# Chunked tanh recurrence with seam checks, followed by a quantised feed-forward network

A Trainium2 kernel in raw Bass, and a series of changes to it. Each change is traced through the code, then its result is given.

The recurrence is cut into 64 chunks of 32 steps that run side by side in 128 columns; PE multiplies, ACT applies tanh, the vector engine forms differences, and all three correct the first 12 steps through `error`, `fixed` and PSUM banks 4 to 7. Seam differences are counted into `redo_flag`; when it is raised, `repair` reruns the steps and `first_again` remakes the first 14 tiles of the first turn. Eight turns of first products go through PSUM, ACT keeps most of the scaled tiles in `keep`, and the vector engine reduces them to a common scale. In the second layer the vector engine and ACT write quantised hidden tiles into an eight-slot ring that PE reads for four output tiles per group. The engines are ordered by counting semaphores only, such as `acc_ready`, `acc_kept`, `own_ready` and `hq_used`.

## The inputs

The reference program's inputs, by name, type and shape:

~~~text
x: float32 [2, 2048, 512]
cond_1024: float32 [2, 512]
L0_cond_Wx: float32 [512, 512]
L0_cond_Wh: float32 [512, 512]
L0_cond_b: float32 [512]
L0_ffn_w1: float32 [2048, 512]
L0_ffn_b1: float32 [2048]
L0_ffn_w2: float32 [512, 2048]
L0_ffn_b2: float32 [512]
~~~

## The kernel

This version passes the check below. Parts that the changes do not touch are left out, as marked.

~~~python
from contextlib import ExitStack
import concourse.bass as bass
from concourse import mybir
ALU = mybir.AluOpType
ACT = mybir.ActivationFunctionType
F32 = mybir.dt.float32
BF16 = mybir.dt.bfloat16
F16 = mybir.dt.float16
U16 = mybir.dt.uint16
I16 = mybir.dt.int16
I32 = mybir.dt.int32
AX_X = mybir.AxisListType.X
AX_XY = mybir.AxisListType.XY
AX_XYZ = mybir.AxisListType.XYZ
P = 128
BATCH, T, D, F = 2, 2048, 512, 2048
KT = D // P
FT = F // P
COLS = P
CHUNKS = COLS // BATCH
STEPS = T // CHUNKS
SEAM = COLS - BATCH
GUESS = 20
FIXED = 12
assert FIXED % 4 == 0 and STEPS % 2 == 0
F16_BOUND = 60000.0
LEFT_OUT = 2.0 ** -11
WH_SCALE = 256.0
SEAM_TOL = 2.0 ** -17
GTOK = 512
NTOK = BATCH * T
GROUPS = NTOK // GTOK
SLOTS_PER_GROUP = GTOK // COLS
FIRST_GROUP = (STEPS - GUESS) // SLOTS_PER_GROUP
assert FIRST_GROUP * SLOTS_PER_GROUP == STEPS - GUESS == FIXED
X_ORDER = tuple((i + FIRST_GROUP) % GROUPS for i in range(GROUPS))
HALF = GTOK // 2
SUM_BANK, CROSS_BANK = 2, 3
GUESS_FROM = 15
def chain_bank(i):
    return (i + 1) % 2
def guess_of(n):
    step = STEPS - GUESS + (n - GUESS_FROM) // 2
    return step if n >= GUESS_FROM and (n - GUESS_FROM) % 2 == 0 and step < STEPS else None
KEPT, SPILL = 4, 3
LAST = 4
HELD = (8, 9, 10, 11)
PLACE = {0: 0, 1: 1, 2: 2, 3: 3, 5: 0, 6: 1, 7: 2}
SPILLED = (5, 6, 7)
TURNS = (1, 5, 6, 7, 3, 0, 2, LAST)
TOKENS = (5, 3, 6, 4, 7, 0, 1, 2)
def tokens(g):
    return TOKENS[g]
STORED_AT = {1: 1, 5: 0, 6: 3, 7: 0, 3: 3, 0: 0, 2: 2}
Q_SLOT = {5: 5, 6: 4, 7: 7, 3: 0, 0: 1, 2: 2, LAST: 6}
AHEAD = 2
assert GROUPS == KEPT + SPILL + 1
QUARTERS = 4
PAIRS = FT // 2
LAST_TURN = GROUPS - 1
UNCHECKED = 14
UNCHECKED_KEPT = 10
FIRST_BANK = (0, 1, 2, 3, 0, 1, 6, 4, 5, 2, 3, 0, 1, 6, 4, 5)
SCALE_ROW_BANK, SCALE_BANK = 0, 1
ROW_BANK, COUNT_BANK = 7, 7
BESIDE_FIX = {5: (0, 3), 6: (3, 6), 7: (6, 9), 8: (9, 12), 9: (12, 15), 10: (15, 16),
              11: (16, 19), 12: (19, 22)}
def holder_of(i):
    before = [e for e in range(i) if FIRST_BANK[e] == FIRST_BANK[i]]
    return before[-1] if before else None
def first_tile(i):
    return (i + 2) % FT
ACC_RING = 4
LATE = HELD[0]
SCALED_PAIRS = (GROUPS - 1) * PAIRS + LATE // 2
EPS = 1e-8
ROUND = 1.5 * 2.0 ** 23
ACT_MAX = 255.0
W_MIN, W_MAX = -128.0, 127.0
LOWEST = -1.0e30
BITS_UNIT = 2.0 ** -24
HQ_RING = 8
OWN = (0, 4, 8, 12)
Y_RING = KT
TOGETHER = 3
IDLE_START = 7
IDLE_HIDDEN = (4, 1, 3)
IDLE_BANK = 7
SPARE_BANK, HIDDEN_BANK = 4, 5
SEAM_LINKS = 4
def rnn_ffn_program(nc, xT, h0T, wx, wh, bT, w1, b1T, w2, b2T, ident, yT):
    with ExitStack() as ctx:
        def sb(name, shape, dt):
            return ctx.enter_context(nc.sbuf_tensor(name, shape, dt))
        def sem(name):
            return ctx.enter_context(nc.semaphore(name))
# ... lines 97 to 99 left out
        def part(at, words, dtype=F32):
            area = arena[:, at:at + words]
            return area if dtype == F32 else area.bitcast(dtype)
# ... lines 103 to 126 left out
        def error_of(t):
            return error_first if t == 0 else error[:, t % 2]
# ... lines 129 to 157 left out
        def last_at(f):
            return f if f < HELD[0] else f - len(HELD)
        def last_pair(f):
            return last_keep[:, last_at(f):last_at(f) + 2, :]
        spill = nc.dram_tensor("spill", (SPILL, P, keep_words), F32, kind="Internal").ap()
# ... lines 163 to 201 left out
        bank = ctx.enter_context(nc.psum_tensor("bank", [P, 8, 512], F32))
# ... lines 203 to 271 left out
        spilled = [sem(f"spilled{n}") for n in range(QUARTERS)]
        fetched = [sem(f"fetched{n}") for n in range(QUARTERS)]
        hid_ready = sem("hid_ready")
        hid_turned = sem("hid_turned")
        hid_row = sem("hid_row")
        hid_spread = sem("hid_spread")
        sums_scale_ready = sem("sums_scale_ready")
        scales1_ready = sem("scales1_ready")
        scales2_ready = sem("scales2_ready")
        relu_ready = sem("relu_ready")
        own_rounded = sem("own_rounded")
        own_ready = sem("own_ready")
        hq_used = sem("hq_used")
        y_acc = sem("y_acc")
        y_half = sem("y_half")
        y_ready = sem("y_ready")
        xb_landed = [sem(f"xb_landed{k}") for k in range(KT)]
        xb_begun = sem("xb_begun")
        xb_ready = sem("xb_ready")
        y_stored = [sem(f"y_stored{k}") for k in range(KT)]
        xT_v = xT.rearrange("(k p) (g t) -> g p k t", p=P, t=GTOK)
        yT_v = yT.rearrange("(k p) (g t) -> g k p t", p=P, t=GTOK)
        xTk_v = xT.rearrange("(k p) (g t) -> g k p t", p=P, t=GTOK)
        w1_v = w1.rearrange("(i a p) d -> i p a d", a=4, p=P)
        w2_v = w2.rearrange("(i p) f -> i p f", p=P)
        def seams_flag(engine):
            return engine.value_load(redo_flag[:, 0:1], min_val=0, max_val=P)
        def redo_wanted(engine):
            return engine.value_load(redo_flag[:, 1:2], min_val=0, max_val=P)
        def while_seams_differ(engine, redo, repair, then):
            with engine.If(redo != 0):
                with engine.Fori(1, CHUNKS) as r:
                    again = seams_flag(engine)
                    with engine.If(again != 0):
                        repair(r)
                then()
        def wx_part(c, r):
            return wx_sb[:, 2 * c:2 * c + 2, r * HALF:(r + 1) * HALF]
        def x_part(i, c, t):
            return x_in[:, X_ORDER[i], 2 * c:2 * c + 2, t * HALF:(t + 1) * HALF]
# ... lines 312 to 320 left out
        def xw_part(i, r, t):
            first = X_ORDER[i] * SLOTS_PER_GROUP + t * (SLOTS_PER_GROUP // 2)
            return xw[:, first:first + SLOTS_PER_GROUP // 2, 2 * r:2 * r + 2, :]
        block = ctx.enter_context(nc.Block())
        @block.sync
        def _(sp):
# ... lines 327 to 331 left out
            def load_x(i, par, first=False):
                if not first:
                    sp.wait_ge(x_landed[par], (i - 2) * 8 if par == 0 else (i - 1) * 8)
                nc.sync.dma_start(x_in[:, X_ORDER[i]], xT_v[X_ORDER[i]]).then_inc(x_landed[par], 16)
            def load_w(g, par, piece):
                sp.wait_ge(w_in_free, g + 1)
                nc.sync.dma_start(*piece).then_inc(w_landed[par], 16)
            def w1_piece(i, par):
                return w_in[:, par, :].rearrange("p (a d) -> p a d", a=4), w1_v[i]
# ... lines 341 to 375 left out
            def fetch(s, quarters):
                sp.wait_ge(relu_ready, (s + 1) * (PAIRS - len(OWN)))
                sp.wait_ge(own_ready, (s + 1) * len(OWN))
                for n in quarters:
                    sp.wait_ge(spilled[n], 16 * SPILL)
# ... lines 381 to 385 left out
            def store(g):
                for d in range(KT):
                    sp.wait_ge(y_ready, Y_RING + g * KT + d + 1)
                    nc.sync.dma_start(yT_v[tokens(g), d], xb[:, d]).then_inc(y_stored[d], 16)
            def load_again(g):
                for d in range(KT):
                    sp.wait_ge(y_stored[d], g * 16)
                    nc.sync.dma_start(xb[:, d], xTk_v[tokens(g), d]).then_inc(xb_landed[d], 16)
# ... lines 394 to 406 left out
        def _(pool):
            nc.gpsimd.dma_start(states[:, 0, :, 0:BATCH], h0T).then_inc(h0_in, 16)
            nc.gpsimd.dma_start(b1_sb[:, :], b1T).then_inc(b12_in, 16)
            nc.gpsimd.dma_start(b2_sb[:, :], b2T).then_inc(b12_in, 16)
            nc.gpsimd.memset(ones[:, :], 1.0).then_inc(ones_set, 1)
            nc.gpsimd.memset(ones_col[:, :], 1.0).then_inc(ones_set, 1)
            def x_sums(i):
                pool.wait_ge(x_landed[i % 2], i * 8 + 8 * (i % 2))
                if i == GROUPS - 2:
                    pool.wait_ge(xw_acc, KT)
                elif i > 2:
                    pool.wait_ge(product[4], i - 2)
                if i == GROUPS - 1:
                    pool.wait_ge(product[3], 1)
                done = 4 * (i - 1)
                nc.gpsimd.tensor_tensor(x_sum(i, 1), x_part(i, 0, 1), x_part(i, 0, 0),
                                        ALU.subtract).then_inc(x_sums_ready, 1)
                pool.wait_ge(x_sums_ready, done + 1)
                nc.gpsimd.tensor_tensor(x_sum(i, 3), x_part(i, 1, 1), x_part(i, 0, 1),
                                        ALU.subtract).then_inc(x_sums_ready, 1)
                nc.gpsimd.tensor_tensor(x_sum(i, 2), x_part(i, 1, 1), x_sum(i, 1),
                                        ALU.subtract).then_inc(x_sums_ready, 1)
                pool.wait_ge(x_sums_ready, done + 3)
                nc.gpsimd.tensor_tensor(x_sum(i, 4), x_part(i, 1, 0), x_sum(i, 2),
                                        ALU.subtract).then_inc(x_sums_ready, 1)
            for i in range(1, GROUPS):
                x_sums(i)
            pool.wait_ge(scales2_ready, 1)
            with pool.Fori(0, GROUPS) as g:
                for d in range(KT):
                    pool.wait_ge(xb_landed[d], g * 16 + 16)
                    pool.sem_inc(xb_begun, 1)
                    nc.gpsimd.tensor_scalar(xb[:, d], xb[:, d], bq2[:, d:d + 1], None,
                                            ALU.add).then_inc(xb_ready, 1)
        @block.tensor
        def _(pe):
# ... lines 443 to 446 left out
            def idle_products(n, at, weights, source):
                for _ in range(n):
                    nc.tensor.matmul(bank[:, at, :], weights, source, start=True, stop=True)
# ... lines 450 to 468 left out
            def guess_bank(s, j):
                return bank[:, 4 + 2 * (s % 2) + j // 2, (j % 2) * COLS:(j % 2) * COLS + SEAM]
# ... lines 471 to 504 left out
            def fix_step(t):
                def add(j, k):
                    at = 4 + 2 * (t % 2) + j // 2
                    first = (j % 2) * COLS
                    return nc.tensor.matmul(bank[:, at, first + BATCH:first + COLS],
                                            wh_high[:, k, j * P:(j + 1) * P],
                                            error_of(t - 1)[:, k, 0:SEAM], start=False,
                                            stop=(k == KT - 1), skip_group_check=True)
                pe.wait_ge(fixed_laid, t)
                pe.wait_ge(error_ready, 2 * t - 1)
                for j, k in ((0, 0), (1, 0), (0, 1), (1, 1), (2, 0), (3, 0)):
                    add(j, k)
                pe.wait_ge(error_ready, 2 * t)
                for j, k in ((0, 2), (0, 3), (1, 2), (1, 3)):
                    mm = add(j, k)
                mm.then_inc(fixed_z, 1)
                for j, k in ((2, 1), (2, 2), (2, 3), (3, 1), (3, 2), (3, 3)):
                    mm = add(j, k)
                mm.then_inc(fixed_z, 1)
# ... lines 524 to 598 left out
            def turn_stat(n, at):
                pe.wait_ge(stat_ready, n + 1)
                nc.tensor.transpose(bank[0:1, at, 0:P], stat[:, :], id32[:, :]).then_inc(stat_turned, 1)
# ... lines 602 to 605 left out
            def count_seams(n, width):
                pe.wait_ge(seams_judged, n + 1)
                nc.tensor.matmul(bank[0:1, COUNT_BANK, 0:width], ones_col[:, :], seam_over[:, 0:width],
                                 start=True, stop=True).then_inc(seams_counted, 1)
# ... lines 610 to 616 left out
            def keep_going(n, at=IDLE_BANK):
                idle_products(n, at, w1t[:, 0, 0:P], w1t[:, 0, 0:GTOK])
# ... lines 619 to 622 left out
            def first_product(f, k, states_in, at):
                return nc.tensor.matmul(bank[:, at, :], w1t[:, k, f * P:(f + 1) * P],
                                        states_in[:, k, :], start=(k == 0), stop=(k == KT - 1))
            def unchecked_product(n, made):
                i, k = n // KT, n % KT
                mm = first_product(first_tile(i), k, q_first, FIRST_BANK[i])
                if i % 2 == 1 and k == KT - 1:
                    mm.then_inc(made, 1)
            def wait_tile_kept(i):
                if i % 2 == 0:
                    pe.wait_ge(first_kept, i // 2 + 1)
                else:
                    pe.wait_ge(acc_kept, ACC_RING + i // 2 + 1)
            def unchecked_products(first, end):
                for n in range(first, end):
                    if n < KT:
                        pe.wait_ge(q_ready, n + 1)
                    if n % KT == 0 and holder_of(n // KT) is not None:
                        wait_tile_kept(holder_of(n // KT))
                    unchecked_product(n, acc_ready)
            fix_step(1)
            turn_stat(0, SCALE_ROW_BANK)
            fix_step(2)
            spread_guess()
            for t in range(3, FIXED + 1):
                fix_step(t)
                if t in BESIDE_FIX:
                    unchecked_products(*BESIDE_FIX[t])
            unchecked_products(BESIDE_FIX[FIXED][1], 6 * KT)
            pe.wait_ge(fixed_ready, 2 * (FIXED - 1))
            unchecked_products(6 * KT, 7 * KT)
            pe.wait_ge(fixed_ready, 2 * FIXED)
            unchecked_products(7 * KT, 9 * KT)
            turn_stat(1, ROW_BANK)
            unchecked_products(9 * KT, 12 * KT)
            count_seams(0, 4)
            unchecked_products(12 * KT, UNCHECKED * KT)
            def first_pair(states_in, pair, last=False):
                for f in (2 * pair, 2 * pair + 1):
                    for k in range(KT):
                        mm = first_product(f, k, states_in, f % 8)
                    if last and f == FT - 2:
                        mm.then_inc(half_ready, 1)
                mm.then_inc(acc_ready, 1)
            def first_products(turn, states_in, last=False):
                for pair in range(PAIRS):
                    pe.wait_ge(acc_kept, turn * PAIRS + pair + 1)
                    first_pair(states_in, pair, last=last)
            pe.wait_ge(flag_ready, 1)
            def repair(r):
                pe.wait_ge(acc_kept, ACC_RING + UNCHECKED_KEPT // 2)
                pe.wait_ge(seams_moved, r)
                pe.sem_inc(repair_begun, 1)
                main_pass(r * STEPS)
                turn_stat(r + 1, ROW_BANK)
                count_seams(r, 2)
                pe.wait_ge(flag_ready, r + 1)
                pe.sem_inc(flag_seen, 1)
            def first_again():
                pe.wait_ge(row_known, 1)
                nc.tensor.matmul(bank[:, SCALE_BANK, 0:1], ones[:, :], stat_row[:, :], start=True,
                                 stop=True).then_inc(row_spread, 1)
                pe.wait_ge(q_again, KT)
                for n in range(UNCHECKED * KT):
                    if n % KT == 0 and holder_of(n // KT) is not None:
                        pe.wait_ge(kept_again, holder_of(n // KT) // 2 + 1)
                    unchecked_product(n, made_again)
                pe.wait_ge(kept_again, UNCHECKED_KEPT // 2)
            while_seams_differ(pe, redo_wanted(pe), repair, first_again)
            unchecked_products(UNCHECKED * KT, FT * KT)
            pe.wait_ge(q_ready, 1 + KT)
            for pair in range(PAIRS):
                if pair < 4:
                    for at in (2 * pair, 2 * pair + 1):
                        if at in FIRST_BANK:
                            wait_tile_kept(max(i for i in range(FT) if FIRST_BANK[i] == at))
                else:
                    pe.wait_ge(acc_kept, PAIRS + pair + 1)
                first_pair(q[:, Q_SLOT[TURNS[1]]], pair)
            for turn in range(2, 4):
                pe.wait_ge(q_ready, turn + KT)
                first_products(turn, q[:, Q_SLOT[TURNS[turn]]])
            with pe.Fori(4, GROUPS - 1) as turn:
                pe.wait_ge(q_ready, turn + KT)
                first_products(turn, q[:, turn - 4])
            pe.wait_ge(q_ready, LAST_TURN + KT)
            first_products(LAST_TURN, q[:, Q_SLOT[LAST]], last=True)
            all_kept = ACC_RING + GROUPS * PAIRS - len(HELD) // 2
# ... lines 711 to 715 left out
                hid_turned, 1)
            keep_going(IDLE_HIDDEN[1], SPARE_BANK)
            pe.wait_ge(hid_row, 1)
            nc.tensor.matmul(bank[:, HIDDEN_BANK, P:P + 1], ones[:, :], stat_row[:, 0:1], start=True,
                             stop=True).then_inc(hid_spread, 1)
            keep_going(IDLE_HIDDEN[2], SPARE_BANK)
            pe.wait_ge(acc_kept, all_kept)
            pe.wait_ge(scales1_ready, 1)
            def second_product(g, f, d):
                return nc.tensor.matmul(bank[:, 4 + d, :], w2t[:, f, d * P:(d + 1) * P],
                                        hq[:, f % HQ_RING, :], start=(f == 0), stop=(f == FT - 1))
            def wait_hidden(g, f):
                first = f - f % 2
                mine = sum(o < first for o in OWN)
                if first in OWN:
                    pe.wait_ge(own_ready, g * len(OWN) + mine + 1)
                else:
                    pe.wait_ge(relu_ready, g * (PAIRS - len(OWN)) + first // 2 - mine + 1)
            def opening_products(g):
                for f in range(2):
                    wait_hidden(g, f)
                    for d in range(KT - 1):
                        if f == 0:
                            pe.wait_ge(y_ready, g * KT + d + 1)
                        second_product(g, f, d)
# ... lines 741 to 743 left out
            def last_products(g):
                for d in range(KT):
                    for f in range(FT - TOGETHER, FT):
                        if d == 0:
                            wait_hidden(g, f)
                        mm = second_product(g, f, d)
                        if d == KT - 1:
                            mm.then_inc(hq_used, 1)
                    if d < KT - 1:
                        mm.then_inc(y_acc, 1)
            def second_products(g):
                opening_products(g)
                for f in range(2, FT - TOGETHER):
                    wait_hidden(g, f)
                    for d in range(KT):
                        mm = second_product(g, f, d)
                    mm.then_inc(hq_used, 1)
                last_products(g)
            with pe.Fori(0, GROUPS) as g:
                second_products(g)
        @block.scalar
        def _(act):
            x0_v = xTk_v[X_ORDER[0]]
            for k in range(KT):
                nc.scalar.dma_start(x_in[:, X_ORDER[0], k, :], x0_v[k]).then_inc(x0_in[k], 16)
            act.wait_ge(small_in, 32)
            def keep_direct(j):
                act.wait_ge(xw_acc, j + 1)
                first = X_ORDER[0] * SLOTS_PER_GROUP
                nc.scalar.activation(xw[:, first:first + SLOTS_PER_GROUP, j, :],
                                     bank[:, j, :].rearrange("p (s c) -> p s c", c=COLS),
                                     ACT.Identity, bias=b_sb[:, j:j + 1]).then_inc(xw_kept, 1)
# ... lines 776 to 798 left out
            def guess_pair(s, a):
                at = 4 + 2 * (s % 2) + a
                return bank[:, at, 0:2 * COLS].rearrange("p (k c) -> p k c", k=2)[:, :, 0:SEAM]
# ... lines 802 to 878 left out
            def late_step(first, s, par):
                exact_tanh(first + s, lambda j: bank[:, 4 - 4 * par + j, 0:COLS],
                           lambda j: states[:, s + 1, j, :])
            def lay_fixed(t):
                if t > 2:
                    act.wait_ge(fixed_ready, 2 * (t - 2))
                at = 4 + 2 * (t % 2)
                laid = bank[:, at:at + 2, 0:2 * COLS].rearrange("p a (k c) -> p a k c", k=2)
                nc.scalar.activation(laid, fixed[:, t - 1].rearrange("p (a k) c -> p a k c", a=2),
                                     ACT.Identity, scale=WH_SCALE).then_inc(fixed_laid, 1)
            def fix_tanh(t):
                for a in range(2):
                    at = 4 + 2 * (t % 2) + a
                    act.wait_ge(fixed_z, 2 * (t - 1) + a + 1)
                    nc.scalar.activation(fixed[:, t - 1, 2 * a:2 * a + 2, :],
                                         bank[:, at, 0:2 * COLS].rearrange("p (k c) -> p k c", k=2),
                                         ACT.Tanh,
                                         scale=1.0 / WH_SCALE).then_inc(fixed_ready, 1)
            def keep_tile(out, f, at, cols=slice(0, GTOK)):
                return nc.scalar.activation(out[:, cols], bank[:, at, cols], ACT.Identity,
                                            bias=bq1[:, f:f + 1], scale=s1_bits[:, f:f + 1])
            def keep_first(i, cols=slice(0, GTOK)):
                f = first_tile(i)
                return keep_tile(keep[:, STORED_AT[TURNS[0]], f, :], f, FIRST_BANK[i], cols)
# ... lines 903 to 916 left out
            def first_pairs_kept(first, end):
                for pair in range(first, end):
                    act.wait_ge(acc_ready, pair + 1)
                    if pair == UNCHECKED_KEPT // 2 - 1:
                        act.wait_ge(error_ready, 2 * FIXED + 2)
                    keep_first(2 * pair).then_inc(first_kept, 1)
                    keep_first(2 * pair + 1).then_inc(acc_kept, 1)
# ... lines 924 to 944 left out
            def kept_once_more():
                act.wait_ge(scales_again, 1)
                for pair in range(UNCHECKED_KEPT // 2):
                    act.wait_ge(made_again, pair + 1)
                    keep_first(2 * pair)
                    keep_first(2 * pair + 1).then_inc(kept_again, 1)
                act.wait_ge(made_again, UNCHECKED // 2)
            while_seams_differ(act, redo_wanted(act), repair, kept_once_more)
# ... lines 953 to 959 left out
            for turn, g in enumerate(TURNS[:-1]):
# ... lines 961 to 969 left out
                for pair in range(PAIRS):
                    act.wait_ge(acc_ready, turn * PAIRS + pair + 1)
                    if turn >= 2:
                        act.wait_ge(kept_seen, (turn - 2) * PAIRS + pair + 1)
                    if staged and pair % (PAIRS // QUARTERS) == 0:
                        act.wait_ge(spilled[pair * QUARTERS // PAIRS], (staged[-1] + 1) * 16)
# ... lines 976 to 1020 left out
        def _(dve):
            def linked(ins, link, value):
                ins.then_inc(link, 1)
                dve.wait_ge(link, value)
# ... lines 1025 to 1027 left out
            W_LINKS = 6
# ... lines 1029 to 1076 left out
            nc.vector.tensor_scalar(wh_high[:, :, :], wh_high[:, :, :], -F16_BOUND, None,
                                    ALU.max).then_inc(wh_split, 1)
            def add_part(i, at, r, t, added):
                kept = xw_part(i, r, t).rearrange("p s j c -> p j s c")
# ... lines 1081 to 1132 left out
            def largest_of(n, s):
                dve.wait_ge(state_ready, n * KT + KT)
                nc.vector.tensor_reduce(slot_max[:, bass.ds(s, 1)], states[:, s, :, :], AX_XY, ALU.max)
# ... lines 1136 to 1147 left out
            def first_errors():
                for a in range(2):
                    dve.wait_ge(state_ready, STEPS * KT + 2 * a + 2)
                    nc.vector.tensor_tensor(error_first[:, 2 * a:2 * a + 2, 0:SEAM],
                                            states[:, STEPS, 2 * a:2 * a + 2, 0:SEAM],
                                            states[:, 0, 2 * a:2 * a + 2, BATCH:COLS],
                                            ALU.subtract).then_inc(error_ready, 1)
            def largest_first_error():
                linked(nc.vector.tensor_reduce(error_max[:, :], error_first[:, :, 0:SEAM], AX_XY,
                                               ALU.max, apply_absolute_value=True), error_link, 3)
                nc.vector.tensor_scalar(seam_max[:, 1:2], error_max[:, :], LEFT_OUT, None,
                                        ALU.mult).then_inc(error_link, 1)
            def largest_unfixed():
                linked(nc.vector.tensor_reduce(slot_max[:, STEPS - 1:STEPS],
                                               states[:, STEPS - 1:STEPS + 1, :, :], AX_XYZ,
                                               ALU.max), error_link, 1)
                nc.vector.tensor_reduce(stat[:, :], slot_max[:, 1:STEPS], AX_X,
                                        ALU.max).then_inc(stat_ready, 1)
            def fix_pair(t, a):
                dve.wait_ge(fixed_ready, 2 * (t - 1) + a + 1)
                nc.vector.tensor_tensor(error[:, t % 2, 2 * a:2 * a + 2, 0:SEAM],
                                        fixed[:, t - 1, 2 * a:2 * a + 2, BATCH:COLS],
                                        states[:, t, 2 * a:2 * a + 2, BATCH:COLS],
                                        ALU.subtract).then_inc(error_ready, 1)
            def largest_fixed(t):
                return nc.vector.tensor_reduce(slot_max[:, t:t + 1], fixed[:, t - 1, :, :], AX_XY,
                                               ALU.max)
            def largest_state(until):
                nc.vector.tensor_reduce(stat[:, :], slot_max[:, 1:until], AX_X,
                                        ALU.max).then_inc(stat_ready, 1)
            def judge_seams(width):
                nc.vector.tensor_scalar(seam_over[:, 0:width], seam_max[:, 0:width], SEAM_TOL, None,
                                        ALU.is_gt).then_inc(seams_judged, 1)
            def largest_row(n):
                dve.wait_ge(stat_turned, n + 1)
                return nc.vector.tensor_reduce(stat_row[:, :], bank[0:1, ROW_BANK, 0:P], AX_X, ALU.max)
            def largest_guess():
                dve.wait_ge(stat_turned, 1)
                nc.vector.tensor_reduce(guess_row[:, :], bank[0:1, SCALE_ROW_BANK, 0:P], AX_X,
                                        ALU.max).then_inc(row_ready, 1)
            def state_scale(link, done):
                linked(nc.vector.tensor_scalar(s_in[:, :], bank[:, SCALE_BANK, 0:1], EPS,
                                               1.0 / ACT_MAX, ALU.max, ALU.mult), link, done + 1)
                linked(nc.vector.reciprocal(s_in_inv[:, :], s_in[:, :]), link, done + 2)
            def raise_flag(n, width):
                dve.wait_ge(seams_counted, n + 1)
                return nc.vector.tensor_reduce(redo_flag[:, 0:1], bank[0:1, COUNT_BANK, 0:width], AX_X,
                                               ALU.max)
            def check_seams(r):
                base = (r - 1) * SEAM_LINKS + 3
                done = (r + 1) * (STEPS * KT) + KT
                def largest(lo, hi, i):
                    nc.vector.tensor_reduce(slot_max[:, STEPS + i:STEPS + i + 1],
                                            states[:, STEPS, lo:hi, :], AX_XY, ALU.max)
                    linked(nc.vector.tensor_tensor(seam_diff[:, lo:hi, 0:SEAM],
                                                   states[:, STEPS, lo:hi, 0:SEAM],
                                                   states[:, 0, lo:hi, BATCH:COLS], ALU.subtract),
                           stat_link, base + 2 * i + 1)
                    linked(nc.vector.tensor_reduce(seam_max[:, i:i + 1], seam_diff[:, lo:hi, 0:SEAM],
                                                   AX_XY, ALU.max, apply_absolute_value=True),
                           stat_link, base + 2 * i + 2)
                dve.wait_ge(state_ready, done - 1)
                largest(0, KT - 1, 0)
                dve.wait_ge(state_ready, done)
                largest(KT - 1, KT, 1)
                largest_state(STEPS + 2)
                largest_row(r + 1)
                judge_seams(2)
                raise_flag(r, 2).then_inc(flag_ready, 1)
                dve.wait_ge(flag_ready, r + 1)
            def group_states(g):
                at = tokens(g) * (KT * GTOK)
                if tokens(g) < FIRST_GROUP:
                    group = fixed_flat[:, at:at + KT * GTOK]
                else:
                    group = states_flat[:, at + D:at + D + KT * GTOK]
                return group.rearrange("p (s k c) -> p k s c", k=KT, c=COLS)
            def quantise_first(k, ready):
                nc.vector.tensor_scalar(
                    q_first_ints[:, k, :].rearrange("p (s c) -> p s c", c=COLS),
                    group_states(TURNS[0])[:, k], s_in_inv[:, :], 0.0, ALU.mult,
                    ALU.max).then_inc(ready, 1)
            def scale_of_sums(chain):
                chain(nc.vector.tensor_scalar(s1[:, :], w1_scale[:, :], s_in[:, :], None, ALU.mult))
                chain(nc.vector.reciprocal(s1_inv[:, :], s1[:, :]))
            def bits_of_sums(chain):
                chain(nc.vector.tensor_scalar(s1_bits[:, :], s1[:, :], 1.0 / BITS_UNIT, None,
                                              ALU.mult))
# ... lines 1236 to 1244 left out
            def chain(ins):
                count[0] += 1
                linked(ins, sc_link, count[0])
            def beside_step(t):
                if t == 1:
                    largest_guess()
                    largest_fixed(1)
                elif t == 2:
                    dve.wait_ge(stat_spread, 1)
                    state_scale(stat_link, 0)
                    quantise_first(0, q_ready)
                elif t == 3:
                    quantise_first(1, q_ready)
                    quantise_first(2, q_ready)
                elif t == 4:
                    quantise_first(3, q_ready)
                    scale_of_sums(chain)
                elif t == 5:
                    bits_of_sums(chain)
                    bias_steps(chain, b1_sb, s1_inv, t1)
                elif t == 6:
                    quantised_bias(chain, bq1, b1_sb, s1, t1)
                    dve.sem_inc(sums_scale_ready, 1)
                else:
                    largest_fixed(t - 5)
            dve.wait_ge(b12_in, 32)
            dve.wait_ge(kept_10, 2 * (GROUPS - 1))
            early_steps(0)
            late_steps(0, STEPS - 2)
            add_late(STEPS - 2, 4, STEPS - 2)
            largest_of(STEPS - 2, STEPS - 2)
            add_late(STEPS - 1, 0, STEPS - 1)
            first_errors()
            largest_unfixed()
            for t in range(1, FIXED):
                for a in range(2):
                    fix_pair(t, a)
                beside_step(t)
            fix_pair(FIXED, 0)
            fix_pair(FIXED, 1)
            for t in range(FIXED - 5, FIXED):
                largest_fixed(t)
            for a, slot in ((0, FIXED), (1, STEPS)):
                last = nc.vector.tensor_reduce(slot_max[:, slot:slot + 1],
                                               fixed[:, FIXED - 1, 2 * a:2 * a + 2, :], AX_XY, ALU.max)
            linked(last, error_link, 2)
            largest_state(STEPS + 1)
            largest_first_error()
            dve.wait_ge(error_ready, 2 * FIXED + 2)
            linked(nc.vector.tensor_reduce(seam_max[:, 2:3], error[:, FIXED % 2, :, 0:SEAM], AX_XY,
                                           ALU.max, apply_absolute_value=True), error_link, 5)
            linked(largest_row(1), stat_link, 3)
            nc.vector.tensor_tensor(seam_over[0:1, 3:4], stat_row[:, :], guess_row[:, :],
                                    ALU.not_equal)
            judge_seams(3)
            raise_flag(0, 3)
            nc.vector.tensor_reduce(redo_flag[:, 1:2], bank[0:1, COUNT_BANK, 0:4], AX_X,
                                    ALU.max).then_inc(flag_ready, 1)
            dve.wait_ge(flag_ready, 1)
            def repair(r):
                nc.vector.tensor_copy(states[:, 0, :, BATCH:COLS],
                                      states[:, STEPS, :, 0:SEAM]).then_inc(seams_moved, 1)
                dve.wait_ge(seams_moved, r)
                dve.sem_inc(repair_begun, 1)
                early_steps(r * STEPS)
                late_steps(r * STEPS, STEPS)
                nc.vector.tensor_copy(fixed[:, :, :, :], states[:, 1:FIXED + 1, :, :]).then_inc(
                    fixed_copied, 1)
                dve.wait_ge(fixed_copied, r)
                check_seams(r)
                dve.sem_inc(flag_seen, 1)
            def scaled_again():
                again = [0]
                def chain_again(ins):
                    again[0] += 1
                    linked(ins, again_link, again[0])
                dve.sem_inc(row_known, 1)
                dve.wait_ge(acc_ready, UNCHECKED // 2)
                dve.wait_ge(acc_kept, ACC_RING + UNCHECKED_KEPT // 2)
                dve.wait_ge(row_spread, 1)
                state_scale(again_link, 0)
# ... lines 1326 to 1332 left out
                dve.sem_inc(scales_again, 1)
                dve.wait_ge(kept_again, UNCHECKED_KEPT // 2)
            while_seams_differ(dve, redo_wanted(dve), repair, scaled_again)
            def quantise(turn):
                states_of = group_states(TURNS[turn])
                for k in range(KT):
                    out = q_ints[:, Q_SLOT[TURNS[turn]], k, :].rearrange("p (s c) -> p s c", c=COLS)
                    last = nc.vector.tensor_scalar(out, states_of[:, k], s_in_inv[:, :], 0.0,
                                                   ALU.mult, ALU.max)
                last.then_inc(q_ready, 1)
            for turn in range(1, AHEAD):
                quantise(turn)
            columns = 0
            for turn, g in enumerate(TURNS):
                if turn + AHEAD < GROUPS:
                    quantise(turn + AHEAD)
                for pair in range(LATE // 2 if g == LAST else PAIRS):
                    f = first_tile(2 * pair) if turn == 0 else 2 * pair
                    dve.wait_ge(acc_kept, ACC_RING + turn * PAIRS + pair + 1)
                    source = last_pair(f) if g == LAST else keep[:, STORED_AT[g], f:f + 2, :]
                    nc.vector.tensor_reduce(hid_parts[:, columns:columns + 1], source, AX_XY,
                                            ALU.max).then_inc(kept_seen, 1)
                    columns += 1
            for f, width in ((LATE, 2), (LATE + 2, 2), (LATE + 4, 2), (LATE + 6, 1), (LATE + 7, 1)):
                if f == FT - 2:
                    dve.wait_ge(half_ready, 1)
                else:
                    dve.wait_ge(acc_ready, (GROUPS - 1) * PAIRS + f // 2 + 1)
                last = nc.vector.tensor_reduce(late_max[:, f - LATE:f - LATE + width],
                                               bank[:, f % 8:f % 8 + width, :], AX_X, ALU.max)
                if f != FT - 2:
                    last.then_inc(acc_seen, 1)
            dve.wait_ge(kept_seen, SCALED_PAIRS)
            dve.wait_ge(acc_seen, PAIRS - HELD[0] // 2)
            chain(nc.vector.tensor_tensor(late_max[:, :], late_max[:, :], s1_bits[:, LATE:FT],
                                          ALU.mult))
            chain(nc.vector.tensor_tensor(hid_parts[:, SCALED_PAIRS:], late_max[:, :],
                                          bq1[:, LATE:FT], ALU.add))
            nc.vector.tensor_reduce(s_hid[:, :], hid_parts[:, :], AX_X, ALU.max).then_inc(hid_ready, 1)
            dve.wait_ge(hid_turned, 1)
            nc.vector.tensor_reduce(stat_row[:, 0:1], bank[0:1, HIDDEN_BANK, 0:P], AX_X,
                                    ALU.max).then_inc(hid_row, 1)
            dve.wait_ge(hid_spread, 1)
            chain(nc.vector.tensor_scalar(s_hid[:, :], bank[:, HIDDEN_BANK, P:P + 1], EPS,
                                          1.0 / ACT_MAX, ALU.max, ALU.mult))
            linked(nc.vector.reciprocal(s_hid_inv[:, :], s_hid[:, :]), scales1_ready, 1)
            def output(g, tiles, last=False):
                for d in tiles:
# ... lines 1381 to 1390 left out
                    nc.vector.scalar_tensor_tensor(
                        out=xb[:, d], in0=bank[:, 4 + d, :], scalar=s2_bits[:, d:d + 1],
                        in1=xb[:, d], op0=ALU.mult, op1=ALU.add).then_inc(y_ready, 1)
            def hidden_pair(g, f, source):
                dve.wait_ge(hq_used, g * FT + f + 2)
                nc.vector.tensor_scalar(hidden[:, f % HQ_RING:f % HQ_RING + 2, :], source,
                                        s_hid_inv[:, :], 0.0, ALU.mult,
                                        ALU.max).then_inc(own_ready, 1)
            def held_pair(g, f):
                for e in range(2):
                    nc.vector.tensor_scalar(u_own[:, e, :], bank[:, (f + e) % 8, :],
                                            scale1[:, f + e:f + e + 1], bias1[:, f + e:f + e + 1],
                                            ALU.mult, ALU.add).then_inc(own_rounded, 1)
                dve.wait_ge(own_rounded, 2)
                dve.wait_ge(hq_used, g * FT + f + 2)
                nc.vector.tensor_scalar(hidden[:, f % HQ_RING:f % HQ_RING + 2, :], u_own[:, :, :], 0.0,
                                        ACT_MAX, ALU.max, ALU.min).then_inc(own_ready, 1)
            def hidden_group(g, source, fetches=None):
                for f in OWN:
                    if f == 4:
                        output(g - 1, range(KT - 1))
                    if f == 8:
                        output(g - 1, range(KT - 1, KT))
                    if fetches is not None:
                        dve.wait_ge(fetched[f * QUARTERS // FT], fetches * 16)
                    if source is None and f in HELD:
                        held_pair(g, f)
                    else:
                        hidden_pair(g, f, last_pair(f) if source is None else source(f))
            for f in OWN[:2]:
                hidden_pair(0, f, keep[:, 0, f:f + 2, :])
            chain(nc.vector.tensor_scalar(s2[:, :], w2_scale[:, :], s_hid[:, :], None, ALU.mult))
            chain(nc.vector.reciprocal(s2_inv[:, :], s2[:, :]))
            chain(nc.vector.tensor_scalar(s2_bits[:, :], s2[:, :], 1.0 / BITS_UNIT, None, ALU.mult))
            bias_steps(chain, b2_sb, s2_inv, t2)
            quantised_bias(chain, bq2, b2_sb, s2, t2)
            chain(nc.vector.tensor_scalar(scale1[:, :], s1_bits[:, :], s_hid_inv[:, :], None, ALU.mult))
            chain(nc.vector.tensor_scalar(bias1[:, :], bq1[:, :], s_hid_inv[:, :], None, ALU.mult))
            dve.sem_inc(scales2_ready, 1)
            for f in OWN[2:]:
                hidden_pair(0, f, keep[:, 0, f:f + 2, :])
            with dve.Fori(1, LAST) as g:
                hidden_group(g, lambda f: keep[:, g, f:f + 2, :])
            hidden_group(LAST, None)
            with dve.Fori(SPILLED[0], GROUPS) as g:
                hidden_group(g, lambda f: keep[:, g - SPILLED[0], f:f + 2, :],
                             fetches=g - (SPILLED[0] - 1))
            output(GROUPS - 1, range(KT), last=True)
def kernel(**inputs):
# ... lines 1440 to 1442 left out
    def steps_first(a):
        a = np.asarray(a).reshape(BATCH, CHUNKS, STEPS, D)
        return np.ascontiguousarray(a.transpose(3, 2, 1, 0).reshape(D, NTOK))
    def by_partition(a, tiles):
        return np.ascontiguousarray(np.asarray(a).reshape(tiles, P).T)
# ... lines 1448 to 1461 left out
    args = [nc.dram_tensor(name, a.shape, mybir.dt.from_np(a.dtype), kind="ExternalInput").ap()
            for name, a in arrays.items()]
    y_t = nc.dram_tensor("y_t", (D, NTOK), F32, kind="ExternalOutput").ap()
# ... lines 1465 to 1469 left out
~~~

## The check

Each version is built for the chip and then run in the instruction-level simulator with its race detector on. The run must end, and the outputs must be finite and agree with the reference within bounds. A version can fail by a data race (a PSUM bank conflict among them), a semaphore race, a deadlock, NaN or inf, wrong values, a read of memory that it has not written, or a refusal by the build. The simulator fills memory that was never written with NaN and refuses most reads of bytes that still belong to an earlier tile.

## Change 1, to the kernel above

This one passes the check and is taken as given; some later changes start from it.

~~~diff
--- before.py
+++ after.py
@@ -648,11 +648,8 @@
                 fix_step(t)
                 if t in BESIDE_FIX:
                     unchecked_products(*BESIDE_FIX[t])
-            unchecked_products(BESIDE_FIX[FIXED][1], 6 * KT)
-            pe.wait_ge(fixed_ready, 2 * (FIXED - 1))
-            unchecked_products(6 * KT, 7 * KT)
             pe.wait_ge(fixed_ready, 2 * FIXED)
-            unchecked_products(7 * KT, 9 * KT)
+            unchecked_products(BESIDE_FIX[FIXED][1], 9 * KT)
             turn_stat(1, ROW_BANK)
             unchecked_products(9 * KT, 12 * KT)
             count_seams(0, 4)
@@ -687,7 +684,6 @@
                     if n % KT == 0 and holder_of(n // KT) is not None:
                         pe.wait_ge(kept_again, holder_of(n // KT) // 2 + 1)
                     unchecked_product(n, made_again)
-                pe.wait_ge(kept_again, UNCHECKED_KEPT // 2)
             while_seams_differ(pe, redo_wanted(pe), repair, first_again)
             unchecked_products(UNCHECKED * KT, FT * KT)
             pe.wait_ge(q_ready, 1 + KT)
@@ -1211,8 +1207,8 @@
                 dve.wait_ge(state_ready, done)
                 largest(KT - 1, KT, 1)
                 largest_state(STEPS + 2)
+                judge_seams(2)
                 largest_row(r + 1)
-                judge_seams(2)
                 raise_flag(r, 2).then_inc(flag_ready, 1)
                 dve.wait_ge(flag_ready, r + 1)
             def group_states(g):
~~~

## Change 2, to the kernel above

~~~diff
--- before.py
+++ after.py
@@ -281,6 +281,7 @@
         relu_ready = sem("relu_ready")
         own_rounded = sem("own_rounded")
         own_ready = sem("own_ready")
+        opening_ready = sem("opening_ready")
         hq_used = sem("hq_used")
         y_acc = sem("y_acc")
         y_half = sem("y_half")
@@ -725,6 +726,9 @@
                 return nc.tensor.matmul(bank[:, 4 + d, :], w2t[:, f, d * P:(d + 1) * P],
                                         hq[:, f % HQ_RING, :], start=(f == 0), stop=(f == FT - 1))
             def wait_hidden(g, f):
+                if f == 0 and isinstance(g, int):
+                    pe.wait_ge(opening_ready, 1)
+                    return
                 first = f - f % 2
                 mine = sum(o < first for o in OWN)
                 if first in OWN:
@@ -759,7 +763,8 @@
                         mm = second_product(g, f, d)
                     mm.then_inc(hq_used, 1)
                 last_products(g)
-            with pe.Fori(0, GROUPS) as g:
+            second_products(0)
+            with pe.Fori(1, GROUPS) as g:
                 second_products(g)
         @block.scalar
         def _(act):
@@ -1417,8 +1422,10 @@
                         held_pair(g, f)
                     else:
                         hidden_pair(g, f, last_pair(f) if source is None else source(f))
-            for f in OWN[:2]:
-                hidden_pair(0, f, keep[:, 0, f:f + 2, :])
+            for f, ready in ((0, opening_ready), (1, own_ready)):
+                nc.vector.tensor_scalar(hidden[:, f, :], keep[:, 0, f, :], s_hid_inv[:, :], 0.0,
+                                        ALU.mult, ALU.max).then_inc(ready, 1)
+            hidden_pair(0, OWN[1], keep[:, 0, OWN[1]:OWN[1] + 2, :])
             chain(nc.vector.tensor_scalar(s2[:, :], w2_scale[:, :], s_hid[:, :], None, ALU.mult))
             chain(nc.vector.reciprocal(s2_inv[:, :], s2[:, :]))
             chain(nc.vector.tensor_scalar(s2_bits[:, :], s2[:, :], 1.0 / BITS_UNIT, None, ALU.mult))
~~~

The change splits the vector engine's first pair of group 0 into two single-tile writes signalled on `opening_ready` and `own_ready`, and takes PE's group 0 out of its loop. Two things are to be checked: whether slots 0 and 1 of `hidden` are free without the `hq_used` wait, and whether `opening_ready` and `own_ready` each cover the tile PE reads after waiting on them.

PE reads slot `f % HQ_RING` of `hq` in `second_product`, and its first call in group 0 stands behind `wait_hidden(0, 0)`. The old `hidden_pair(0, 0, ...)` waited for `hq_used` at 0 * 16 + 0 + 2 = 2. Second products, which increment `hq_used`, need tile 0 first, so in a kernel that runs to its end that wait was met before any of them and held back no reader. Slots 0 and 1 are free. Tile 8, which takes slot 0 again, keeps its wait for 10.

The write of `hidden[:, 0, :]` takes `opening_ready` to 1, and the one wait on it, emitted by `second_products(0)` at `f == 0`, asks for 1. The write of `hidden[:, 1, :]` takes `own_ready` to 1; tile 1 has `first` 0 and `mine` 0 and asks for 1. Tiles 4, 8 and 12 still bring 2, 3 and 4. In `pe.Fori(1, GROUPS)` the body is traced once with a run-time `g`, so tile 0 there asks `own_ready` for 4g + 1, past the four increments of each earlier group. Each wait covers its tile.

Verdict: it passes the check.

Result: the version passed the check.

## Change 3, on top of change 2

~~~diff
--- before.py
+++ after.py
@@ -726,9 +726,6 @@
                 return nc.tensor.matmul(bank[:, 4 + d, :], w2t[:, f, d * P:(d + 1) * P],
                                         hq[:, f % HQ_RING, :], start=(f == 0), stop=(f == FT - 1))
             def wait_hidden(g, f):
-                if f == 0 and isinstance(g, int):
-                    pe.wait_ge(opening_ready, 1)
-                    return
                 first = f - f % 2
                 mine = sum(o < first for o in OWN)
                 if first in OWN:
~~~

The change removes the `opening_ready` branch from `wait_hidden`, so that PE's tile 0 of group 0 waits on `own_ready` like every other own tile. Two things are to be checked: whether `own_ready` at 1 implies that the write of `hidden[:, 0, :]` has landed, and whether the increment of `opening_ready` may be left with no wait.

The vector engine issues the write of `hidden[:, 0, :]` with an increment of `opening_ready`, then the write of `hidden[:, 1, :]` with the first increment of `own_ready` in the kernel. For `second_products(0)` and `f == 0`, `wait_hidden` now finds `first` 0 and `mine` 0 and asks `own_ready` for 0 * 4 + 0 + 1 = 1. The Trainium skill's PSUM page says that VectorE's queue is strict FIFO and that an update attached to an engine instruction fires on its completion. The second write therefore completes behind the first, and a count of 1 stands for both. `quantise` relies on the same rule when only the last of its four writes increments `q_ready`.

`opening_ready` receives one increment, from the vector engine, and `wait_hidden` held its only wait. An increment blocks no engine, so the semaphore simply stays at 1. The `own_ready` counts do not move: tiles 1, 4, 8 and 12 give 4 in group 0, each later group gives 4, and PE asks for 4g + 1 to 4g + 4. No wait is left without its increment.

Verdict: it passes the check.

Result: the version passed the check.

## Change 4, on top of change 2

~~~diff
--- before.py
+++ after.py
@@ -763,8 +763,7 @@
                         mm = second_product(g, f, d)
                     mm.then_inc(hq_used, 1)
                 last_products(g)
-            second_products(0)
-            with pe.Fori(1, GROUPS) as g:
+            with pe.Fori(0, GROUPS) as g:
                 second_products(g)
         @block.scalar
         def _(act):
~~~

The change puts PE's group 0 back into one `pe.Fori(0, GROUPS)` loop, while `opening_ready` and the two single-tile writes stay. Two things are to be checked: whether the `own_ready` threshold that tile 0 of group 0 now waits for covers the write of `hidden[:, 0, :]`, and whether the `own_ready` counts of later groups still match the vector engine's increments.

Inside `pe.Fori(0, GROUPS)` the body is traced once and `g` is a run-time value, so `isinstance(g, int)` is false and no wait on `opening_ready` is emitted. Tile 0 takes the general branch: `first` is 0, `mine` is 0, and PE waits for `own_ready` at 4g + 1, which is 1 in the first trip. The first increment of `own_ready` belongs to the write of `hidden[:, 1, :]`, issued right after the write of `hidden[:, 0, :]` on the same engine. The Trainium skill states that VectorE's queue is strict FIFO, so the count 1 follows both writes and covers tile 0 and tile 1.

In group 0 the vector engine adds one for tile 1 and one each for the pairs at 4, 8 and 12, which makes 4. `hidden_group` adds one per entry of `OWN` for groups 1 to 7, through `hidden_pair` or `held_pair`, so 4 each and 32 in all. PE asks for 4g + 1, 4g + 2, 4g + 3 and 4g + 4 at tiles 0, 4, 8 and 12. Every threshold meets the increment of its own pair, and the unawaited `opening_ready` stops nobody.

Verdict: it passes the check.

Result: the version passed the check.

## Change 5, on top of change 1

~~~diff
--- before.py
+++ after.py
@@ -1162,7 +1162,7 @@
             def fix_pair(t, a):
                 dve.wait_ge(fixed_ready, 2 * (t - 1) + a + 1)
                 nc.vector.tensor_tensor(error[:, t % 2, 2 * a:2 * a + 2, 0:SEAM],
-                                        fixed[:, t - 1, 2 * a:2 * a + 2, BATCH:COLS],
+                                        fixed[:, t - 1, 2 * a:2 * a + 2, 0:SEAM],
                                         states[:, t, 2 * a:2 * a + 2, BATCH:COLS],
                                         ALU.subtract).then_inc(error_ready, 1)
             def largest_fixed(t):
@@ -1207,8 +1207,8 @@
                 dve.wait_ge(state_ready, done)
                 largest(KT - 1, KT, 1)
                 largest_state(STEPS + 2)
+                largest_row(r + 1)
                 judge_seams(2)
-                largest_row(r + 1)
                 raise_flag(r, 2).then_inc(flag_ready, 1)
                 dve.wait_ge(flag_ready, r + 1)
             def group_states(g):
~~~

The change makes `fix_pair` read columns `0:SEAM` of `fixed` instead of `BATCH:COLS`, and puts `largest_row` back before `judge_seams` in `check_seams`. Two things are to be checked: whether the results come out right with the `error` that `fix_pair` now forms, through the redo path if it runs, and whether PE refills bank 5 only after `keep_first(8)`'s repeated read there.

`fixed[:, t - 1]` and `states[:, t]` hold the same step with two columns per chunk, so the new operands subtract one chunk from its neighbour. The largest magnitude in `error[:, 0]` after `fix_pair(12, a)` goes to `seam_max[:, 2:3]`, which `judge_seams(3)` compares with 2^-17. Neighbouring chunks process different tokens, so `redo_flag` is raised. `repair` overwrites `fixed` from `states`, which discards the wrong corrections, and then `first_again` runs.

There ACT repeats `keep_first(0)` to `keep_first(9)` and adds one to `kept_again` per pair. PE's largest wait is 4, at index 13, whose holder is 6; it covers indices 0 to 7. Index 8 lies in bank 5 and is read in the fifth pair. PE then makes indices 14 and 15. Index 14 refills bank 4, whose holder 7 is covered. Index 15 refills bank 5 behind `wait_tile_kept(8)`, that is `first_kept` at 5, reached by the original keep before `repair`; the repeat adds nothing to it. PE may write bank 5 while ACT reads it, which the Trainium skill's PSUM page calls a collision.

Verdict: it fails with a data race.

Result: the version failed with a data race.

~~~text
PsumBankConflict: PSUM bank conflict (core 0): PE WRITE(bank) and the earlier Activation READ(bank) both use PSUM bank 5, partitions 0-31, and nothing orders them: the earlier instruction is Activation instruction #437 and engine PE is only synchronized with Activation instructions through #436. Two engines may not access one 2048-byte PSUM bank within the same 32-partition quadrant at the same time, reads included and whether or not their bytes overlap (here partitions 0-127 on Activation and 0-127 on PE): the bank is one single-ported RAM per partition and the hardware does not arbitrate. On trn2 the NEFF runs to completion and NRT reports TRAINIUM_NC_ERROR_TYPE_PSUM_COLLISION (NRT_EXEC_COMPLETED_WITH_ERR, code 1004), a colliding read can return corrupted data and a colliding Activation or DVE write is mostly dropped; measured for every pairing of a PE write, an Activation read or write and a DVE read or write in one block, clean across quadrants and across banks. Order the two with a semaphore wait, or put them on different banks. (neuron-cc's scheduler fences such pairs, in a pass concourse does not run; Tile serializes the accesses to each PSUM bank.)
[cut]
~~~

## Change 6, on top of change 1

~~~diff
--- before.py
+++ after.py
@@ -684,6 +684,7 @@
                     if n % KT == 0 and holder_of(n // KT) is not None:
                         pe.wait_ge(kept_again, holder_of(n // KT) // 2 + 1)
                     unchecked_product(n, made_again)
+                pe.wait_ge(kept_again, UNCHECKED_KEPT // 2)
             while_seams_differ(pe, redo_wanted(pe), repair, first_again)
             unchecked_products(UNCHECKED * KT, FT * KT)
             pe.wait_ge(q_ready, 1 + KT)
@@ -1162,7 +1163,7 @@
             def fix_pair(t, a):
                 dve.wait_ge(fixed_ready, 2 * (t - 1) + a + 1)
                 nc.vector.tensor_tensor(error[:, t % 2, 2 * a:2 * a + 2, 0:SEAM],
-                                        fixed[:, t - 1, 2 * a:2 * a + 2, BATCH:COLS],
+                                        fixed[:, t - 1, 2 * a:2 * a + 2, 0:SEAM],
                                         states[:, t, 2 * a:2 * a + 2, BATCH:COLS],
                                         ALU.subtract).then_inc(error_ready, 1)
             def largest_fixed(t):
@@ -1207,8 +1208,8 @@
                 dve.wait_ge(state_ready, done)
                 largest(KT - 1, KT, 1)
                 largest_state(STEPS + 2)
+                largest_row(r + 1)
                 judge_seams(2)
-                largest_row(r + 1)
                 raise_flag(r, 2).then_inc(flag_ready, 1)
                 dve.wait_ge(flag_ready, r + 1)
             def group_states(g):
~~~

The change restores PE's closing `kept_again` wait in `first_again` and the order of `largest_row` and `judge_seams`, and makes `fix_pair` read columns `0:SEAM` of `fixed`. Two things are to be checked: whether a wrong `error` raises `redo_flag` through `seam_max`, and whether the redo path, once taken, rebuilds all that depends on `fixed` with every bank refill ordered behind its readers.

With `0:SEAM` of `fixed` against `BATCH:COLS` of `states`, `fix_pair` subtracts the states of adjacent chunks, which process different tokens. After step 12 those differences stand in `error[:, 0]`; the reduction with `apply_absolute_value=True` puts their largest into `seam_max[:, 2:3]`. `judge_seams(3)` marks it above 2^-17, PE counts the marks, and `raise_flag(0, 3)` and the reduction over columns 0 to 3 set both columns of `redo_flag`.

In `repair` PE first waits for `acc_kept` at 4 + 5 = 9, so the ten kept indices are read before `main_pass` reuses their banks. The vector engine overwrites all 12 slots of `fixed` from `states`. `largest_row(r + 1)` reads bank 7 before `judge_seams(2)` on one FIFO engine, so `count_seams(r, 2)`, behind `seams_judged`, writes bank 7 after that read. PE leaves the round behind `flag_ready` at r + 1, after `raise_flag` has read the count. In `first_again` waits of 1 to 4 guard the banks reused inside the loop. The closing wait for `kept_again` at 5 covers indices 8 and 9, in banks 5 and 2, before index 15 refills bank 5. Every refill follows its reader.

Verdict: it passes the check.

Result: the version passed the check.
